# A change to a kernel

A Trainium2 kernel in raw Bass. Each change is traced through the code before it is run; then its result is given, and at the end why.

## The inputs

From the reference program:

~~~python
kernel_name = 'mk_seq_postln_d1_jaxref_r8_668b85'
~~~

The reference program's inputs, by name, type and shape:

~~~text
L0_attn_x: float32 [1, 2048, 128]
L0_attn_q_proj_weight: float32 [128, 128]
L0_attn_k_proj_weight: float32 [128, 128]
L0_attn_v_proj_weight: float32 [128, 128]
L0_attn_o_proj_weight: float32 [128, 128]
L0_ffn_ln1_w: float32 [128]
L0_ffn_ln1_b: float32 [128]
L0_ffn_w_qkv: float32 [128, 384]
L0_ffn_w_proj: float32 [128, 128]
L0_ffn_ln2_w: float32 [128]
L0_ffn_ln2_b: float32 [128]
L0_ffn_gate_w: float32 [128, 8]
L0_ffn_gate_b: float32 [8]
L0_ffn_w1: float32 [8, 128, 512]
L0_ffn_w2: float32 [8, 512, 128]
~~~

## The kernel

This version passes the check below. Parts that the changes do not touch are left out, as marked.

~~~python
from contextlib import ExitStack
import numpy as np
import concourse.bass as bass
from concourse import mybir
ALU = mybir.AluOpType
ACT = mybir.ActivationFunctionType
AX = mybir.AxisListType
F32 = mybir.dt.float32
BF16 = mybir.dt.bfloat16
F32R = mybir.dt.float32r
U32 = mybir.dt.uint32
I32 = mybir.dt.int32
S = 2048
D = 128
H = 16
DK = D // H
E = 8
HID = 4 * D
EPS = 1e-5
THETA = 10000.0
P = 128
NP = 2
ROWS = NP * NP * DK
BLK = 512
NB = S // BLK
TB = BLK // P
G = 4
HG = H // G
PAIRS = H // 2
SCALE = float(1.0 / np.sqrt(DK))
VW = DK + 1
# ... lines 32 to 35 left out
RDMA = 16 * HG
SHIFT = {1: 0.0, 2: 58.0}
OVER = 72.0
BELOW = 66.0
TS = 32
# ... lines 41 to 48 stand in the diff
PREP_AT = (
# ... lines 50 to 56 stand in the diff
def steps_of(causal, qb):
    return TB * (qb + 1) if causal else S // P
def run_list():
    found, t = [], 0
    for a in (1, 2):
        for qb in range(NB):
# ... lines 63 to 67 left out
            for g, k0, k1 in spans:
                found.append(dict(a=a, qb=qb, g=g, k0=k0, k1=k1, t0=t, at=at, n=len(found), closes=k1 == T, opens=k0 == 0,
                                  last=g == G - 1, turn=((a - 1) * NB + qb) * G + g))
                t, at = t + k1 - k0, at + k1 - k0
# ... lines 72 to 74 left out
    return [r for r in RUNS if (r["a"], r["qb"]) == (a, qb)]
def first_step(a, qb):
    return runs_in(a, qb)[0]["t0"] if qb < NB else RUNS[-1]["t0"] + S // P if a == 2 else first_step(2, 0)
def side_order(at, turn, down):
    ops = [(at[r], "up", r) for r in range(ROUNDS)]
# ... lines 80 to 88 stand in the diff
def build(nc, xT_d, x_d, wa_d, wo_d, wqkv_d, wproj_d, ln1w_d, ln1b_d, ln2w_d, ln2b_d, gw_d, gb_d,
          w1_d, w2_d, cos_d, sin_d, ident_d, blk_d, cmask_d, iota_d, kc_d, out_d):
    ctx = ExitStack()
    with ctx:
        def sb(name, shape, dt=F32):
            return ctx.enter_context(nc.sbuf_tensor(name, shape, dt))
        def sem(name):
            return ctx.enter_context(nc.semaphore(name))
        KA = sb("key_rows", [P, G * S], F32R)
        QA = sb("query_rows", [P, 2 * G * BLK], F32R)
        QS = sb("query_rows_apart", [P, P], F32R)
# ... lines 100 to 103 left out
        W1 = parts[:, 0:half_parts]
        stage = parts[:, half_parts:half_parts + 7 * HID].rearrange("p (g n) -> p g n", n=HID)
        V = sb("values", [P, (S // P) * H * VW])
        V2 = sb("values_2", [P, (S // P) * H * VW])
        Pr = sb("probs", [P, 2, HG, BLK])
# ... lines 109 to 114 left out
        W2 = early[:, S:3 * S]
# ... lines 116 to 129 left out
        tg = sqk[:, 0:4 * BLK].bitcast(F32).rearrange("p (n t) -> p n t", n=2)
        zb = sb("z_rows", [P, TB, D])
        att = sb("attn_rows", [P, TB, D])
        hT = sb("h_cols", [P, BLK])
        yb = wa[:, 0:TB * D].rearrange("p (i d) -> p i d", i=TB)
        xg = [early[:, 2 * BLK:3 * BLK], qa[:, :]]
# ... lines 136 to 141 stand in the diff
            at = t * TS
            return sorted_cols(at // BLK)[:, at % BLK:at % BLK + TS]
        ident = sb("ident", [P, P])
        blkf = sb("blk_f", [P, H])
        blk = sb("blk", [P, H], BF16)
        before = sb("before", [P, P])
        ln = sb("ln_wb", [P, 4])
        gw = sb("gate_w", [P, E])
        gb = sb("gate_b", [P, E])
        iota = sb("iota", [P, E])
# ... lines 152 to 182 left out
        dest, owner = ints[:, 0:TB], ints[0:1, 16:16 + NT]
# ... lines 184 to 187 left out
        ps = ctx.enter_context(nc.psum_tensor("ps", [P, 8, BLK], F32))
        sums, ps7 = ps[:, 6, :], ps[:, 7, :]
        ps7r = ps7.rearrange("p (i d) -> p i d", i=TB)
        ld_a, ld_w, ld_x, ld_e, ld_c = (sem(n) for n in ("ld_a", "ld_w", "ld_x", "ld_e", "ld_cmask"))
        ld_b = [sem(f"ld_b{b}") for b in range(NB)]
        ld_m, ld_k, z_clear = sem("ld_m"), sem("ld_k"), sem("z_clear")
        init, zeros_set = sem("init"), sem("zeros_set")
        dch, pch = sem("dve_chain"), sem("pool_chain")
        S_set, exp, pv, evac_done, recip, pt, normed, cut_done, cut_seen = (
            sem(n) for n in ("scores", "exp", "values_mm", "sums_taken", "recip", "turned", "normed", "cut", "cut_seen"))
        att_set, post_t, post_e, post_p, post_x = (sem(n) for n in ("att_set", "post_t", "post_e", "post_p", "post_x"))
        diag_set, bound_mm, bound_taken, ok_set, ok_mm, flag = (
            sem(n) for n in ("bound_diag_set", "bound_mm", "bound_taken", "ok_set", "ok_mm", "flag"))
        A = {}
        for a in (1, 2):
            s = {}
            for n in ("q_proj", "k_proj", "v_proj", "q_taken", "k_taken", "v_taken", "q_split", "k_split",
                      "sq_q", "sq_k", "nk_mm", "nk_max", "nq_mm", "nq_taken"):
                s[n] = sem(f"a{a}_{n}")
            for n in ("staged", "scored", "masked", "max", "exp", "turned", "copied", "summed", "unit", "att"):
                s["gen_" + n] = sem(f"a{a}_gen_{n}")
            A[a] = s
        k_out = [sem(f"k_out{b}") for b in range(NB)]
        q_out = [sem(f"q_out{b}") for b in range(NB)]
        k_rows = [sem(f"k_rows{b}") for b in range(NB)]
        k_early = [sem(f"k_rows_early{g}") for g in range(G)]
        k_late, mask_free, gen_passed = sem("k_rows_late"), sem("cmask_free"), sem("general_passed")
        q_rows = [sem(f"q_rows{n}") for n in range(2)]
        for n in ("k_sum", "q_sum", "q_cut"):
            A[1][n] = sem(f"a1_{n}")
        z, zT, hTs, kbd, low_mm, low_taken = (
# ... lines 219 to 225 stand in the diff
        def side_bank(b, k):
            return 7 if b < NB - 1 else 7 - k % 4
        def score_banks(t, p):
            at = 2 * ((2 * t + p) % SLOTS)
            return ps[:, at:at + 2, :]
        KAv = KA[:, :].rearrange("p (g t) -> p g t", g=G)
        QAv = QA[:, :].rearrange("p (s g t) -> p s g t", s=2, g=G)
        kaf, qaf = KAv.bitcast(F32), QAv.bitcast(F32)
        values_of = {1: V, 2: V2}
        Vv, V2v = (t[:, :].rearrange("p (k h w) -> p k h w", h=H, w=VW) for t in (V, V2))
        def rounded(p3, b):
            return p3[:, b, 0, :].bitcast(F32R)
        def run_step(r, n):
            causal, kt = r["a"] == 1, r["k0"] + n
            cut = causal and kt >= r["qb"] * TB
            done = sum(TB for q in RUNS[:r["n"]] if q["a"] == 1)
            return dict(r=r, t=r["t0"] + n, kt=kt, lo=(kt % TB) * P if cut else 0,
                        cut=2 * (done + kt % TB) + 1 if cut else None, start=n == 0, stop=kt == r["k1"] - 1)
        block = ctx.enter_context(nc.Block())
        @block.sync
        def _(sp):
# ... lines 247 to 265 left out
            def rows_in(rows, scratch, a, g0, g1, t0, t1, done):
                src = scratch[a - 1].rearrange("i j d (g f) t -> f (i j d) g t", f=HG)
                for f in range(HG):
                    sp.dma_start(rows[f * ROWS:(f + 1) * ROWS], src[f, :, g0:g1, t0:t1]).then_inc(done, 16)
# ... lines 270 to 300 left out
            def scored(a, b):
                sp.wait_ge(S_set, 2 * first_step(a, b + 1))
# ... lines 303 to 314 left out
            for g, r in enumerate(runs_in(1, NB - 1)):
                sp.wait_ge(S_set, 2 * (r["t0"] + S // P))
# ... lines 317 to 324 left out
            sp.dma_start(W1.rearrange("p (e n) -> p e n", e=E), w1_d.rearrange("e p n -> p e n")).then_inc(ld_m, 16)
# ... lines 326 to 346 left out
        def _(pe):
            def mm(out, l, r, start=True, stop=True):
                return nc.tensor.matmul(out, l, r, start=start, stop=stop, skip_group_check=True)
            def turned(out, rows, m=P):
                for i in range(TB):
                    last = nc.tensor.transpose(out[0:m, i * P:(i + 1) * P], rows(i), ident[:, :])
                return last
            def project1(b):
# ... lines 355 to 357 left out
                for n in (2, 3, 0, 1):
                    name = "q" if n < 2 else "k"
                    pe.wait_ge(s[name + "_taken"], b)
                    mm(ps[:, n, :], wa[:, n * D:(n + 1) * D], src).then_inc(s[name + "_proj"], 1)
                pe.wait_ge(s["v_taken"], b)
                for i in range(TB):
                    last = mm(ps[:, 4, i * D:(i + 1) * D], src[:, i * P:(i + 1) * P], wa[:, 4 * D:5 * D])
                last.then_inc(s["v_proj"], 1)
# ... lines 366 to 369 left out
            def project2_keys(b):
# ... lines 371 to 373 left out
                mm(ps7, wqkv[:, D:2 * D], hT[:, :]).then_inc(s["k_proj"], 1)
            def project2_queries(b):
# ... lines 376 to 378 left out
                mm(ps7, wqkv[:, 0:D], hT[:, :]).then_inc(s["q_proj"], 1)
            def project2_values(b):
# ... lines 381 to 383 left out
                for i in range(TB):
                    last = mm(ps[:, 7, i * D:(i + 1) * D], hT[:, i * P:(i + 1) * P], wqkv[:, 2 * D:3 * D])
                last.then_inc(s["v_proj"], 1)
            def key_norms(a, b):
# ... lines 388 to 396 left out
                mm(ps[0:H, 7, :], blk[:, :], sq[:, 1, :]).then_inc(s["nk_mm"], 1)
            def query_norms(a, b):
# ... lines 399 to 409 left out
                mm(ps[0:H, 6 if a == 1 else 7, :], blk[:, :], sq[:, 0, :]).then_inc(s["nq_mm"], 1)
            def lows(b, i):
# ... lines 412 to 416 left out
                mm(ps7, sq[:, 2, i * P:(i + 1) * P], kblk[:, :]).then_inc(low_mm, 1)
            def bounds(a, *after):
# ... lines 419 to 421 left out
                mm(ps[:, 7, 0:H], onesf[0:H, :], kdg[:, :]).then_inc(bound_mm, 1)
            def count_ok(a, *after):
# ... lines 424 to 426 left out
                mm(ps[0:1, 7, 0:1], oks[:, 1:2], onesf[:, 0:1]).then_inc(ok_mm, 1)
# ... lines 428 to 436 left out
            def general(a, qb, steps):
                s = A[a]
                banks, older = general_tiles(a, qb)
                vals = values_of[a]
                units = HG * G * TB
                if qb == 0:
                    pe.wait_ge(flag, a)
                    bad[a] = pe.value_load(flags[0:1, a - 1:a], min_val=0, max_val=P)
                with pe.If(bad[a] != 0):
                    pe.wait_ge(exp, 2 * steps + 2)
                    with pe.Fori(0, G) as g:
                        with pe.Fori(0, TB) as i:
                            with pe.Fori(0, HG) as hh:
                                pe.wait_ge(s["gen_staged"], g * (TB * HG) + i * HG + hh + (qb * units + 1))
                                for c in range(banks):
                                    last = mm(ps[:, c, :], QS[:, :], KA[:, bass.ds(g * S + c * BLK, BLK)])
                                last.then_inc(s["gen_scored"], 1)
                                for c in range(banks):
                                    seen = (g * (TB * HG) + i * HG + hh) * banks + (older * units + c + 1)
                                    pe.wait_ge(s["gen_exp"], seen)
                                    turned(ps[:, c, :], lambda j: gen_p[:, j * P:(j + 1) * P]).then_inc(s["gen_turned"], 1)
                                    pe.wait_ge(s["gen_copied"], seen)
                                    for j in range(TB):
                                        last = mm(ps[:, 4, 0:VW], gen_pT[:, j * P:(j + 1) * P],
                                                  vals[:, bass.ds(g * (HG * VW) + hh * VW + (c * TB + j) * H * VW, VW)],
# ... lines 462 to 478 stand in the diff
                pe.wait_ge(exp, 2 * t + p + 3)
                if step["cut"] is not None:
                    pe.wait_ge(cut_done, step["cut"] + p)
                if step["start"] and p == 0 and r["n"]:
                    pe.wait_ge(evac_done, r["n"])
                for odd in range(2):
                    first = max(0, (lo - odd + 1) // 2)
                    if first > 1:
                        continue
                    for hh in range(2):
                        h = 2 * p + hh
                        at = 32 * (2 * odd + hh)
                        w = vals[:, step["kt"], r["g"] * HG + h, :]
                        src = Pr[:, t % 2, h, :].rearrange("k (j o q) -> k j o q", o=2, q=P)[:, first:, odd, :]
                        last = mm(sums[at:at + VW, 2 * p * P + first * P:2 * (p + 1) * P], w, src,
                                  start=step["start"] and p == 0, stop=step["stop"])
                last.then_inc(pv, 1)
            def turn(r, after):
                pe.wait_ge(evac_done, r["n"] + 1)
                turn_taken()
                if after is not None:
                    pe.wait_ge(*after)
                turned(ps7, lambda i: accs[:, i * P:(i + 1) * P]).then_inc(pt, 1)
                turns[0] = r["turn"] + 1
            def post_turn(n):
                pe.wait_ge(att_set, n + 1)
                turned(ps7, lambda i: att[:, i, :]).then_inc(post_t, 1)
            def post_project(n):
                pe.wait_ge(post_e, n + 1)
                for i in range(TB):
                    last = mm(ps[:, 7, i * D:(i + 1) * D], attT[:, i * P:(i + 1) * P], (wo if n < NB else wproj)[:, :])
                last.then_inc(post_p, 1)
# ... lines 511 to 517 left out
            def m_gate(b):
                pe.wait_ge(m_h, b + 1)
                for i in range(TB):
                    last = mm(ps[:, 7, i * E:(i + 1) * E], hT[:, i * P:(i + 1) * P], gw[:, :])
                last.then_inc(m_g, 1)
            def m_ranks(b):
# ... lines 524 to 532 stand in the diff
                for r in range(4 * n, min(ROUNDS, 4 * n + 4)):
                    last = nc.tensor.transpose(ps[:, side_bank(b, k), r % 4 * P:(r % 4 + 1) * P], zsl[:, r, :], ident[:, :])
# ... lines 535 to 543 stand in the diff
                side_free(b, k)
                for c in range(TB):
                    last = nc.tensor.transpose(ps[:, side_bank(b, k), c * P:(c + 1) * P], xg[r % 2][:, c * P:(c + 1) * P], ident[:, :])
# ... lines 547 to 587 stand in the diff
                    freed += [(at, m_taken, b * OPS + k + 1) for k, (at, _, _) in enumerate(IN_SHADE)]
                    if b:
                        freed = [(0, m_taken, b * OPS)] + freed
                    return freed
                s, b, at = A[2], n - 1, PREP_AT[n - 1]
                freed += [(at[0], hTs, n)]
                freed += [(p, s[name], n) for p, name in zip(at[1:6], ("k_taken", "q_taken", "v_taken", "nk_max", "nq_taken"))]
                freed += [(p, low_taken, LOWS * b + i + 1) for i, p in enumerate(at[6])]
                if b == NB - 1:
                    freed += [(BOUND2_AT, bound_taken, 2), (OK2_AT, flag, 2)]
                return freed
            def side_of(a, qb):
# ... lines 600 to 606 stand in the diff
                    for k, (at, name, r) in enumerate(IN_SHADE):
                        todo[at] = [lambda k=k, name=name, r=r: side_op[name](b, k, r)]
                    return todo
                b, at = n - 1, PREP_AT[n - 1]
                ops = (z_turn, project2_keys, project2_queries, project2_values, lambda b: key_norms(2, b), lambda b: query_norms(2, b))
                for p, f in zip(at, ops):
                    todo[p] = [lambda f=f: f(b)]
                for i, p in enumerate(at[6]):
                    todo[p] = [lambda i=i: lows(b, i)]
                if b == NB - 1:
                    todo[BOUND2_AT] = [lambda: bounds(2, low_taken, LOWS * NB)]
                    todo[OK2_AT] = [lambda: count_ok(2, bound_taken, 2)]
                return todo
# ... lines 620 to 623 left out
            query_norms(1, 0)
            for b in range(1, NB):
                if b + 1 < NB:
                    project1(b + 1)
                key_norms(1, b)
# ... lines 629 to 644 stand in the diff
            post_project(2 * NB - 1)
            m_turn(b)
            m_gate(b)
            m_ranks(b)
            for k, (_, name, r) in enumerate(AT_END):
                side_op[name](b, k, r)
        @block.scalar
        def _(act):
            def exps(step):
                r, t, lo = step["r"], step["t"], step["lo"]
                for p in range(2):
                    act.wait_ge(pv, 2 * t + p + 5)
                    act.wait_ge(S_set, 2 * t + p + 1)
                    nc.scalar.activation(Pr[:, t % 2, 2 * p:2 * p + 2, lo:BLK], score_banks(t, p)[:, :, lo:BLK],
                                         ACT.Exp, bias=-SHIFT[r["a"]], scale=SCALE).then_inc(exp, 1)
            bad = {}
            def general(a, qb):
                s = A[a]
                banks, older = general_tiles(a, qb)
                units = HG * G * TB
                if qb == 0:
                    act.wait_ge(flag, a)
                    bad[a] = act.value_load(flags[0:1, a - 1:a], min_val=0, max_val=P)
                with act.If(bad[a] != 0):
                    with act.Fori(0, G) as g:
                        with act.Fori(0, TB) as i:
                            with act.Fori(0, HG) as hh:
                                for c in range(banks):
                                    unit = g * (TB * HG) + i * HG + hh
                                    if c:
                                        act.wait_ge(s["gen_turned"], unit * banks + (older * units + c))
                                    else:
                                        act.wait_ge(s["gen_max"], unit + (qb * units + 1))
                                    nc.scalar.activation(gen_p, ps[:, c, :], ACT.Exp, bias=gen_max[:, 0:1], scale=SCALE
                                                         ).then_inc(s["gen_exp"], 1)
# ... lines 680 to 687 left out
            def tanh(b, r):
                act.wait_ge(m_arg, b * ROUNDS + r + 1)
                nc.scalar.activation(tg[:, r % 2, :], tg[:, r % 2, :], ACT.Tanh,
                                     scale=float(np.sqrt(2.0 / np.pi) * 0.044715)).then_inc(m_tanh, 1)
            def first_parts(b, name, work, p3, n):
# ... lines 693 to 696 left out
                nc.scalar.activation(rounded(p3, b), work[:, :], ACT.Copy)
                nc.scalar.activation(sq[:, n, :], work[:, :], ACT.Square).then_inc(s["sq_k" if n else "q_cut"], 1)
            act.wait_ge(init, 2)
            for b in range(NB):
                first_parts(b, "k", ka, k3, 1)
                first_parts(b, "q", qa, q3, 0)
                act.wait_ge(A[1]["v_proj"], b + 1)
                nc.scalar.activation(Vv[:, b * TB:(b + 1) * TB, :, 0:DK],
                                     ps[:, 4, :].rearrange("p (i h d) -> p i h d", i=TB, h=H),
                                     ACT.Copy).then_inc(A[1]["v_taken"], 1)
# ... lines 707 to 722 stand in the diff
            def link(ins):
                chain[0] += 1
                ins.then_inc(pch, 1)
                pool.wait_ge(pch, chain[0])
# ... lines 727 to 736 left out
            def cut(t, i):
                for p in range(2):
                    pool.wait_ge(exp, t * 2 + (p + 3))
                    pool.sem_inc(cut_seen, 1)
                    at = Pr[:, i % 2, 2 * p:2 * p + 2, i * P:(i + 1) * P]
# ... lines 742 to 746 left out
            def rows_sent(b):
                pool.wait_ge(m_dest, b + 1)
                if b == 0:
                    pool.wait_ge(z_clear, 16 * ROUNDS // 2)
                for i in range(TB):
# ... lines 752 to 758 stand in the diff
                    for n in range(NB):
                        pool.wait_ge(k_out[n], 64)
                for r in range(ROUNDS):
# ... lines 762 to 776 stand in the diff
                for i in range(TB):
                    nc.gpsimd.indirect_dma_start(out=zb[:, i, :], out_offset=None, in_=y_sorted,
                                                 in_offset=bass.IndirectOffsetOnAxis(ap=dest[:, i:i + 1], axis=0)).then_inc(m_back, 16)
            link(nc.gpsimd.memset(V[:, :], 1.0))
# ... lines 781 to 783 left out
            pool.sem_inc(exp, 2)
            for b in range(NB):
                split1(b)
            link(nc.gpsimd.memset(V2[:, :], 1.0))
# ... lines 788 to 797 left out
        def _(dve):
            chain = [0]
            def link(ins):
                chain[0] += 1
                ins.then_inc(dch, 1)
                dve.wait_ge(dch, chain[0])
            tt, ts, copy = nc.vector.tensor_tensor, nc.vector.tensor_scalar, nc.vector.tensor_copy
# ... lines 805 to 827 left out
            def rotate1(b):
# ... lines 829 to 834 left out
                tt(kr[:, :], ps[:, 3, :], sin[:, c], ALU.mult).then_inc(s["k_taken"], 1)
# ... lines 836 to 838 left out
                tt(qr[:, :], ps[:, 1, :], sin[:, c], ALU.mult).then_inc(s["q_taken"], 1)
            def norms1(b):
# ... lines 841 to 843 left out
                tt(sq[:, 2, :], q3[:, b, 0, :], k3[:, b, 0, :], ALU.mult).then_inc(s["sq_q"], 1)
# ... lines 845 to 862 left out
            def bound(a):
# ... lines 864 to 867 left out
                ts(kdg[:, :], ident[0:H, 0:H], u, 1.03, ALU.mult, ALU.mult).then_inc(diag_set, 1)
                dve.wait_ge(bound_mm, a)
                mark(ts(small_u[:, :], ps[:, 7, 0:H], (SHIFT[a] + OVER) / SCALE, None, ALU.is_le), bound_taken, a)
            def check(a):
# ... lines 872 to 875 left out
                ts(oks[:, 1:2], oks[:, 0:1], -1.0, 1.0, ALU.mult, ALU.add).then_inc(ok_set, 1)
# ... lines 877 to 880 left out
            def general(a, qb):
                s = A[a]
                banks, older = general_tiles(a, qb)
                units = HG * G * TB
                each = 3 if a == 1 else 2
                if qb == 0:
                    bad[a] = dve.value_load(flags[0:1, a - 1:a], min_val=0, max_val=P)
                with dve.If(bad[a] != 0):
                    if a == 1:
                        dve.wait_ge(ld_c, 16)
                    dve.wait_ge(z_clear, 16 * ROUNDS // 2)
                    dve.wait_ge(ld_k, 16)
                    dve.wait_ge(q_rows[qb % 2], RDMA * (2 * (a - 1) + qb // 2 + 1))
                    with dve.Fori(0, G) as g:
                        with dve.Fori(0, TB) as i:
                            with dve.Fori(0, HG) as hh:
                                unit = g * (TB * HG) + i * HG + hh
                                chained = unit * each + qb * units * each
                                ts(QS[:, :], QA[:, bass.ds(g * BLK + i * P + qb % 2 * G * BLK, P)].bitcast(F32),
                                   of_head[:, bass.ds(hh, 1)], None, ALU.mult).then_inc(s["gen_staged"], 1)
                                dve.wait_ge(s["gen_scored"], unit + (qb * units + 1))
                                if a == 1:
                                    tt(ps[:, banks - 1, :], ps[:, banks - 1, :], cmask[:, bass.ds(i * -P + 3 * P, BLK)], ALU.add
                                       ).then_inc(s["gen_masked"], 1)
                                    dve.wait_ge(s["gen_masked"], chained + 1)
                                nc.vector.tensor_reduce(gen_max[:, :], ps[:, 0:banks, :], AX.XY, ALU.max).then_inc(s["gen_masked"], 1)
                                dve.wait_ge(s["gen_masked"], chained + (each - 1))
                                ts(gen_max[:, :], gen_max[:, :], -SCALE, None, ALU.mult).then_inc(s["gen_max"], 1)
                                for c in range(banks):
                                    dve.wait_ge(s["gen_turned"], unit * banks + (older * units + c + 1))
                                    copy(gen_pT, ps[:, c, :]).then_inc(s["gen_copied"], 1)
                                dve.wait_ge(s["gen_summed"], unit + (qb * units + 1))
                                nc.vector.reciprocal(gen_rec[:, :], ps[:, 4, DK:VW]).then_inc(s["gen_masked"], 1)
                                dve.wait_ge(s["gen_masked"], chained + each)
                                ts(gen_att[:, bass.ds(i * D + g * (HG * DK) + hh * DK, DK)], ps[:, 4, 0:DK], gen_rec[:, 0:1], None,
                                   ALU.mult).then_inc(s["gen_unit"], 1)
                    dve.wait_ge(s["gen_unit"], (qb + 1) * units)
                dve.sem_inc(gen_passed, 1)
# ... lines 919 to 924 left out
            def evac(r):
                dve.wait_ge(pv, 2 * (LEAD + r["t0"] + r["k1"] - r["k0"]))
                if r["opens"] and r["closes"]:
                    ins = copy(accs[:, :], sums)
                elif r["closes"]:
                    ins = tt(accs[:, :], sums, half[:, r["g"], :], ALU.add)
                else:
                    ins = copy(half[:, r["g"], :], sums)
                ins.then_inc(evac_done, 1)
# ... lines 934 to 963 left out
            def split2(b, due):
# ... lines 965 to 968 left out
                ts(hT[:, :], ps7, ln[:, 0:1], ln[:, 1:2], ALU.mult, ALU.add).then_inc(hTs, 1)
# ... lines 970 to 980 left out
                tt(k3[:, b, 1, :], ka[:, :], k3[:, b, 0, :], ALU.subtract).then_inc(s["k_split"], 1)
                tt(sq[:, 1, :], ka[:, :], ka[:, :], ALU.mult).then_inc(s["sq_k"], 1)
# ... lines 983 to 991 left out
                tt(sq[:, 0, :], qa[:, :], qa[:, :], ALU.mult).then_inc(s["sq_q"], 1)
                tt(q3[:, b, 1, :], qa[:, :], q3[:, b, 0, :], ALU.subtract).then_inc(s["q_split"], 1)
                if b == 0:
                    tt(kblk[:, :].rearrange("p (h t) -> p h t", h=H),
                       k3[:, 0, 0, 0:NSUB].unsqueeze(1).to_broadcast([P, H, NSUB]),
                       blk[:, :].unsqueeze(2).to_broadcast([P, H, NSUB]), ALU.mult).then_inc(kbd, 1)
# ... lines 998 to 1006 left out
            def route(b):
# ... lines 1008 to 1010 left out
                ts(hT[:, :], ps7, ln[:, 2:3], ln[:, 3:4], ALU.mult, ALU.add).then_inc(m_h, 1)
# ... lines 1012 to 1040 left out
                link(tt(sums_of, ntile.unsqueeze(1).to_broadcast([P, 2 * E, E]), tri, ALU.mult))
                link(nc.vector.tensor_reduce(ends, sums_of, AX.X, ALU.add))
                link(tt(place, ps[:, 7, 0:TB * E].rearrange("p (i e) -> p i e", e=E),
                        ends[:, 0:E].unsqueeze(1).to_broadcast([P, TB, E]), ALU.add))
                link(tt(place, place, oh[:, :, :], ALU.mult))
                link(nc.vector.tensor_reduce(destf, place, AX.X, ALU.add))
                mark(copy(dest, destf), m_dest, b + 1)
                passed = wide[:, 0:NT * E].rearrange("p (t e) -> p t e", e=E)
                link(tt(passed, ends[:, E:2 * E].unsqueeze(1).to_broadcast([P, NT, E]),
                        numbers.unsqueeze(2).to_broadcast([P, NT, E]), ALU.is_le))
                link(nc.vector.tensor_reduce(tilef, passed, AX.X, ALU.add))
# ... lines 1052 to 1058 stand in the diff
                dve.wait_ge(m_tanh, b * ROUNDS + r + 1)
                x, t = xg[r % 2], tg[:, r % 2, :]
                nc.vector.scalar_tensor_tensor(out=x, in0=t, scalar=1.0, in1=x, op0=ALU.add, op1=ALU.mult
                                               ).then_inc(m_hid, 1)
            def experts(b, order, due):
                for k, (at, name, r) in enumerate(order):
                    if name == "turn":
# ... lines 1066 to 1073 stand in the diff
                        mark(ts(c, side[:, 0:c.shape[1]], ln[:, 2:3], ln[:, 3:4], ALU.mult, ALU.add), m_taken, n)
                    elif name == "up":
                        mark(copy(xg[r % 2], side), m_taken, n)
                        gelu_arg(b, r)
                    elif name == "turn":
                        mark(copy(hTs2[:, :], side), m_taken, n)
                    else:
                        mark(ts(yS[:, r, :], side[:, 0:D], 0.5, None, ALU.mult), m_taken, n)
            def add_experts(b):
                xb = xn[:, b * TB:(b + 1) * TB, :]
                dve.wait_ge(m_back, 16 * TB * (b + 1))
                link(tt(xb, xb, zb[:, :, :], ALU.add))
            def finish(b):
                xb = xn[:, b * TB:(b + 1) * TB, :]
                layernorm(xb, xb).then_inc(m_out, 1)
            def attention(a, qb):
# ... lines 1090 to 1096 stand in the diff
                        events.append((r["at"] + TURN_STEP, lambda: general(a, qb)))
                events.sort(key=lambda e: e[0])
                def due(step):
                    while events and events[0][0] <= step:
                        events.pop(0)[1]()
# ... lines 1102 to 1111 left out
                elif a == 1 or qb == 0:
                    if n == NB:
                        dve.wait_ge(z_clear, 16 * ROUNDS // 2)
                        link(ts(before[:, :], cmask[:, 3 * P:4 * P], 0.0, None, ALU.is_lt))
                        dve.sem_inc(mask_free, 1)
                    due(10)
                    rows_to_h(n - 1, due)
                    split2(n - 1, due)
                    if n == NB:
                        due(BOUND2_AT)
                        bound(2)
                        check(2)
                        due(OK2_AT)
                        take_ok(2)
                else:
# ... lines 1127 to 1133 stand in the diff
                    experts(qb - 1, IN_SHADE, due)
                due(S)
            nc.vector.memset(half[:, 0, 0:2 * D], 0.0).then_inc(zeros_set, 1)
            nc.vector.memset(sums, 0.0)
            link(nc.vector.memset(onesf[:, :], 1.0))
# ... lines 1139 to 1163 left out
def kernel(**inputs):
# ... lines 1165 to 1201 left out
    for name, a in given.items():
        a = np.ascontiguousarray(a)
        arrays[f"in_{name}"] = a
        args.append(nc.dram_tensor(f"in_{name}", a.shape, mybir.dt.from_np(a.dtype), kind="ExternalInput").ap())
# ... lines 1206 to 1209 left out
~~~

## The check

Each version is built for the chip and then run in the instruction-level simulator with its race detector on. The run must end, and the outputs must be finite and agree with the reference within bounds. A version can fail by a data race, a semaphore race, a deadlock, NaN or inf, wrong values, a read of memory that it has not written, or a refusal by the build. The simulator fills memory that was never written with NaN and refuses most reads of bytes that still belong to an earlier tile.

## Change 1, to the kernel above

~~~diff
--- before.py
+++ after.py
@@ -41,8 +41,8 @@
 NT = 24
 ROUNDS = NT * TS // P
 SORTED = NT * TS
-UP_AT = (26, 32, 38, 44, 50, 56)
-SORTED_AT = (24, 25)
+UP_AT = (24, 30, 36, 42, 48, 54)
+SORTED_AT = (21, 22)
 TANH_AT = {at + 2: r for r, at in enumerate(UP_AT)}
 SLOTS = 3
 TURN_STEP = 3
@@ -50,7 +50,7 @@
     (13, 14, 15, 17, 20, 21, (22, 24, 26, 28)),
     (13, 17, 19, 21, 23, 25, (28, 32, 36, 40)),
     (14, 17, 20, 22, 24, 26, (28, 32, 36, 40)),
-    (13, 14, 16, 18, 20, 22, (25, 26, 29, 30)),
+    (15, 16, 18, 20, 22, 23, (25, 26, 29, 30)),
 )
 BOUND1_AT, OK1_AT = 1, 9
 BOUND2_AT, OK2_AT = 38, 42
@@ -80,9 +80,16 @@
     ops += [(at[r] + turn, "turn", r) for r in range(ROUNDS)]
     ops += [(at[r] + down, "down", r) for r in range(ROUNDS)]
     return [(SORTED_AT[n], "sorted", n) for n in range(2)] + sorted(ops)
-IN_SHADE = side_order(UP_AT, 5, 7)
+IN_SHADE = side_order(UP_AT, 4, 7)
 AT_END = side_order(tuple(30 + 6 * r for r in range(ROUNDS)), 8, 13)
 OPS = len(IN_SHADE)
+def taken(b, name, r):
+    if b < NB - 1:
+        return b * OPS + 1 + [(n, q) for _, n, q in IN_SHADE].index((name, r))
+    order = [(n, q) for _, n, q in AT_END]
+    return b * OPS + sum(n != "up" for n, _ in order[:order.index((name, r)) + 1])
+def issued(b, name, r):
+    return b * OPS + 1 + [(n, q) for _, n, q in (IN_SHADE if b < NB - 1 else AT_END)].index((name, r))
 def general_tiles(a, qb):
     banks = qb + 1 if a == 1 else NB
     return banks, sum(b + 1 if a == 1 else NB for b in range(qb))
@@ -136,6 +143,16 @@
         hTs2 = ka
         w1s = [stage[:, g, :] for g in range(4)]
         w2s = [stage[:, 4 + g, :] for g in range(3)] + [early[:, 3 * BLK:4 * BLK]]
+        def w2_of(b, r):
+            if b < NB - 1 or r % 2 == 0:
+                return w2s
+            return [V[:, g * HID:(g + 1) * HID] for g in range(4)]
+        def w1_of(b, r):
+            if b < NB - 1 or r == 3:
+                return w1s
+            if r == 2:
+                return [V2[:, g * HID:(g + 1) * HID] for g in range(4)]
+            return [Pr[:, r % 2, g, :] for g in range(4)]
         def sorted_cols(n):
             return hT[:, :] if n == 0 else early[:, SORTED:SORTED + SORTED - BLK]
         def slots(t):
@@ -219,7 +236,7 @@
             sem(n) for n in ("a2_z", "a2_zT", "a2_hT", "k_blockdiag_set", "low_mm", "low_taken"))
         m_z, m_zT, m_h, m_g, m_oh, m_rank, m_dest, m_owner = (
             sem(f"m_{n}") for n in ("z", "zT", "h", "g", "oh", "rank", "dest", "owner"))
-        m_w1, m_w2 = sem("m_w1_staged"), sem("m_w2_staged")
+        m_w1, m_w2, m_x = sem("m_w1_staged"), sem("m_w2_staged"), sem("m_x_taken")
         m_sent, m_sorted, m_side, m_taken, m_arg, m_tanh, m_hid, m_stored, m_back, m_out, m_done = (
             sem(f"m_{n}") for n in ("rows_sent", "rows_sorted", "side_mm", "side_taken", "tanh_arg", "tanh", "hid",
                                     "y_stored", "y_back", "out", "done"))
@@ -462,17 +479,16 @@
                                                   c == j == 0, c == banks - 1 and j == TB - 1)
                                 last.then_inc(s["gen_summed"], 1)
                     pe.wait_ge(s["gen_unit"], (qb + 1) * units)
-            def scores(step):
+            def scores(step, p):
                 r, t = step["r"], step["t"]
-                for p in range(2):
-                    if 2 * t + p:
-                        pe.wait_ge(exp, 2 * t + p)
-                    for hh in range(2):
-                        rows = slice((2 * p + hh) * ROWS, (2 * p + hh + 1) * ROWS)
-                        last = mm(score_banks(t, p)[:, hh, step["lo"]:BLK],
-                                  KAv[rows, r["g"], step["kt"] * P:(step["kt"] + 1) * P],
-                                  QAv[rows, r["qb"] % 2, r["g"], step["lo"]:BLK])
-                    last.then_inc(S_set, 1)
+                if 2 * t + p:
+                    pe.wait_ge(exp, 2 * t + p)
+                for hh in range(2):
+                    rows = slice((2 * p + hh) * ROWS, (2 * p + hh + 1) * ROWS)
+                    last = mm(score_banks(t, p)[:, hh, step["lo"]:BLK],
+                              KAv[rows, r["g"], step["kt"] * P:(step["kt"] + 1) * P],
+                              QAv[rows, r["qb"] % 2, r["g"], step["lo"]:BLK])
+                last.then_inc(S_set, 1)
             def values(step, p):
                 r, t, lo = step["r"], step["t"], step["lo"] // P
                 vals = Vv if r["a"] == 1 else V2v
@@ -524,9 +540,16 @@
                 pe.wait_ge(m_oh, b + 1)
                 mm(ps[:, 7, 0:(TB + 1) * E], onesf[:, :], small[:, 0:(TB + 1) * E], True, False)
                 mm(ps[:, 7, 0:TB * E], before[:, :], oh[:, :, :].rearrange("p i e -> p (i e)"), False, True).then_inc(m_rank, 1)
-            def side_free(b, k, needs=0):
+            def side_free(b, k, needs=None):
                 turn_taken()
-                pe.wait_ge(m_taken, b * OPS + (k if b < NB - 1 else max(k - 3, needs)))
+                if b < NB - 1:
+                    pe.wait_ge(m_taken, b * OPS + k)
+                    return
+                for name, r in ([AT_END[k - 4][1:]] if k >= 4 else []) + ([needs] if needs else []):
+                    if name == "up":
+                        pe.wait_ge(m_x, r + 1)
+                    else:
+                        pe.wait_ge(m_taken, taken(b, name, r))
             def m_sorted_turn(b, k, n):
                 pe.wait_ge(m_sorted, 16 * (b + 1))
                 side_free(b, k)
@@ -535,9 +558,9 @@
                 last.then_inc(m_side, 1)
             def m_up(b, k, r):
                 pe.wait_ge(m_w1, 4 * (b * ROUNDS + r + 1))
-                side_free(b, k, 2)
+                side_free(b, k, ("sorted", 1))
                 for g in range(4):
-                    last = mm(ps[g * TS:(g + 1) * TS, side_bank(b, k), :], slots(4 * r + g), w1s[g])
+                    last = mm(ps[g * TS:(g + 1) * TS, side_bank(b, k), :], slots(4 * r + g), w1_of(b, r)[g])
                 last.then_inc(m_side, 1)
             def m_hid_turn(b, k, r):
                 pe.wait_ge(m_hid, b * ROUNDS + r + 1)
@@ -547,41 +570,52 @@
                 last.then_inc(m_side, 1)
             def m_down(b, k, r):
                 pe.wait_ge(m_w2, 4 * (b * ROUNDS + r + 1))
-                side_free(b, k, 1 + [(n, q) for _, n, q in AT_END].index(("turn", r)))
+                side_free(b, k, ("turn", r))
                 for c in range(TB):
                     for g in range(4):
                         last = mm(ps[g * TS:(g + 1) * TS, side_bank(b, k), 0:D], hTs2[:, c * P + g * TS:c * P + (g + 1) * TS],
-                                  w2s[g][:, c * P:(c + 1) * P], c == 0, c == TB - 1)
+                                  w2_of(b, r)[g][:, c * P:(c + 1) * P], c == 0, c == TB - 1)
                 last.then_inc(m_side, 1)
             side_op = dict(sorted=m_sorted_turn, up=m_up, turn=m_hid_turn, down=m_down)
-            def run(r, side, freed, old):
-                mine = [run_step(r, n) for n in range(r["k1"] - r["k0"])]
+            late = []
+            def late_values(newest):
+                closed = False
+                while late and 2 * late[0][0]["t"] + late[0][1] <= newest - 3:
+                    step, p = late[0]
+                    if closed and step["start"] and p == 0 and newest <= 2 * step["t"] + 3:
+                        break
+                    values(step, p)
+                    closed = step["stop"] and p == 1
+                    late.pop(0)
+            def run(r, side, freed, old, since):
                 keys_there(r)
-                for n, step in enumerate(mine):
-                    pos = r["at"] + n
-                    scores(step)
-                    if n == 0 and old:
-                        values(old[-2], 1)
-                        values(old[-1], 0)
-                    elif n == 1 and old:
-                        values(old[-1], 1)
-                    elif n == 2:
-                        values(mine[0], 0)
-                    if n >= 2:
-                        values(mine[n - 2], 1)
-                        values(mine[n - 1], 0)
-                    if n == TURN_STEP and old and old[-1]["r"]["closes"]:
-                        turn(old[-1]["r"], next((c[1:] for c in reversed(freed) if c[0] < pos), None))
-                    if n == TURN_STEP and r["last"]:
-                        general(r["a"], r["qb"], step["t"] + 1)
-                    for f in side.get(pos, ()):
-                        f()
-                return mine
+                for n in range(r["k1"] - r["k0"]):
+                    step, pos = run_step(r, n), r["at"] + n
+                    turning = n == TURN_STEP and old is not None and old["closes"]
+                    due = turning or pos in side
+                    for p in range(2):
+                        scores(step, p)
+                        late.append((step, p))
+                        since += 1
+                        if since == 1 and due:
+                            if turning:
+                                turn(old, next((c[1:] for c in reversed(freed) if c[0] < pos), None))
+                            for f in side.get(pos, ()):
+                                f()
+                            since, due = 0, False
+                        if n == TURN_STEP and r["last"] and p == 1:
+                            late_values(2 * step["t"] + p)
+                            general(r["a"], r["qb"], step["t"] + 1)
+                            since = 0
+                        if since == 2:
+                            late_values(2 * step["t"] + p)
+                            since = 0
+                return since
             def freed_in(a, qb):
                 n = (a - 1) * NB + qb
                 if n == 0:
                     return [(BOUND1_AT, bound_taken, 1), (OK1_AT, flag, 1)]
-                freed = [(7, post_x, n)]
+                freed = [(6, post_x, n)]
                 if a == 2 and qb:
                     b = qb - 1
                     freed += [(13, m_dest, b + 1)]
@@ -600,7 +634,7 @@
                 n = (a - 1) * NB + qb
                 if n == 0:
                     return {BOUND1_AT: [lambda: bounds(1, A[1]["nk_max"], NB)], OK1_AT: [lambda: count_ok(1, bound_taken, 1)]}
-                todo = {5: [lambda: post_turn(n - 1)], 7: [lambda: post_project(n - 1)]}
+                todo = {5: [lambda: post_turn(n - 1)], 6: [lambda: post_project(n - 1)]}
                 if a == 2 and qb:
                     b = qb - 1
                     todo.update({10: [lambda: m_turn(b)], 11: [lambda: m_gate(b)], 13: [lambda: m_ranks(b)]})
@@ -629,16 +663,15 @@
                 query_norms(1, b)
             for name in ("k_taken", "q_taken", "v_taken", "nk_max", "nq_taken"):
                 pe.wait_ge(A[1][name], NB)
-            mine = None
+            old, since = None, 0
             for a in (1, 2):
                 for qb in range(NB):
                     pe.wait_ge(q_rows[qb % 2], RDMA * (2 * (a - 1) + qb // 2 + 1))
                     side, freed = side_of(a, qb), freed_in(a, qb)
                     for r in runs_in(a, qb):
-                        mine = run(r, side, freed, mine)
-            values(mine[-2], 1)
-            values(mine[-1], 0)
-            values(mine[-1], 1)
+                        since = run(r, side, freed, old, since)
+                        old = r
+            late_values(2 * (old["t0"] + S // P) + 2)
             turn(RUNS[-1], None)
             b = NB - 1
             post_turn(2 * NB - 1)
@@ -707,16 +740,24 @@
             for a in (1, 2):
                 for qb in range(NB):
                     attention(a, qb)
+            b = NB - 1
+            def stage_up(r):
+                for g in range(4):
+                    e = act.value_load(owner[0:1, 4 * r + g:4 * r + g + 1], min_val=0, max_val=E - 1)
+                    nc.scalar.activation(w1_of(b, r)[g], W1[:, bass.ds(e * HID, HID)], ACT.Copy).then_inc(m_w1, 1)
             act.wait_ge(m_owner, NB)
+            for r in range(4):
+                stage_up(r)
             for r in range(ROUNDS + 1):
                 if r < ROUNDS:
-                    if r:
-                        act.wait_ge(m_side, (NB - 1) * OPS + 1 + [(n, q) for _, n, q in AT_END].index(("up", r - 1)))
-                    for g in range(4):
-                        e = act.value_load(owner[0:1, 4 * r + g:4 * r + g + 1], min_val=0, max_val=E - 1)
-                        nc.scalar.activation(w1s[g], W1[:, bass.ds(e * HID, HID)], ACT.Copy).then_inc(m_w1, 1)
+                    k = [q[1:] for q in AT_END].index(("up", r))
+                    act.wait_ge(m_side, issued(b, "up", r))
+                    nc.scalar.activation(xg[r % 2], ps[:, side_bank(b, k), :], ACT.Copy)
+                    nc.scalar.activation(tg[:, r % 2, :], ps[:, side_bank(b, k), :], ACT.Square).then_inc(m_x, 1)
                 if r:
-                    tanh(NB - 1, r - 1)
+                    tanh(b, r - 1)
+                if 1 <= r < ROUNDS - 3:
+                    stage_up(r + 3)
         @block.gpsimd
         def _(pool):
             chain = [0]
@@ -752,7 +793,6 @@
                     nc.gpsimd.indirect_dma_start(out=z_sorted, out_offset=bass.IndirectOffsetOnAxis(ap=dest[:, i:i + 1], axis=0),
                                                  in_=zb[:, i, :], in_offset=None).then_inc(m_sent, 16)
             def rows_back(b):
-                order = [(n, q) for _, n, q in (IN_SHADE if b < NB - 1 else AT_END)]
                 pool.wait_ge(m_owner, b + 1)
                 if b == 0:
                     pool.wait_ge(ld_m, 16 * (1 + E))
@@ -762,15 +802,16 @@
                     mine = [pool.value_load(owner[0:1, t:t + 1], min_val=0, max_val=E - 1) for t in range(4 * r, 4 * r + 4)]
                     if b < NB - 1:
                         if r:
-                            pool.wait_ge(m_side, b * OPS + 1 + order.index(("up", r - 1)))
+                            pool.wait_ge(m_side, issued(b, "up", r - 1))
                         for g, e in enumerate(mine):
                             nc.gpsimd.tensor_copy(w1s[g], W1[:, bass.ds(e * HID, HID)]).then_inc(m_w1, 1)
-                    if r:
-                        pool.wait_ge(m_side, b * OPS + 1 + order.index(("down", r - 1)))
+                    ago = 1 if b < NB - 1 else 2
+                    if r >= ago:
+                        pool.wait_ge(m_side, issued(b, "down", r - ago))
                     for g, e in enumerate(mine):
-                        nc.gpsimd.tensor_copy(w2s[g], W2[:, bass.ds(e * HID, HID)]).then_inc(m_w2, 1)
+                        nc.gpsimd.tensor_copy(w2_of(b, r)[g], W2[:, bass.ds(e * HID, HID)]).then_inc(m_w2, 1)
                 for r0, r1 in ((0, 4), (4, ROUNDS)):
-                    pool.wait_ge(m_taken, b * OPS + 1 + order.index(("down", r1 - 1)))
+                    pool.wait_ge(m_taken, taken(b, "down", r1 - 1))
                     nc.gpsimd.dma_start(y_sorted[r0 * P:r1 * P, :].rearrange("(r p) d -> p r d", p=P), yS[:, r0:r1, :]
                                         ).then_inc(m_stored, 16)
                 pool.wait_ge(m_stored, 32 * (b + 1))
@@ -1052,7 +1093,8 @@
                 mark(ts(owner, tilef[0:1, :], float(E - 1), None, ALU.min), m_owner, b + 1)
             def gelu_arg(b, r):
                 x, t = xg[r % 2], tg[:, r % 2, :]
-                link(tt(t, x, x, ALU.mult))
+                if b < NB - 1:
+                    link(tt(t, x, x, ALU.mult))
                 nc.vector.scalar_tensor_tensor(out=t, in0=t, scalar=1.0 / 0.044715, in1=x, op0=ALU.add, op1=ALU.mult
                                                ).then_inc(m_arg, 1)
             def gelu(b, r):
@@ -1066,8 +1108,12 @@
                         due(at - 1)
                         gelu(b, r)
                     due(at)
-                    n = b * OPS + k + 1
-                    dve.wait_ge(m_side, n)
+                    if name == "up" and b == NB - 1:
+                        dve.wait_ge(m_x, r + 1)
+                        gelu_arg(b, r)
+                        continue
+                    n = taken(b, name, r)
+                    dve.wait_ge(m_side, issued(b, name, r))
                     side = ps[:, side_bank(b, k), :]
                     if name == "sorted":
                         c = sorted_cols(r)
@@ -1090,7 +1136,7 @@
                 events = []
                 for r in runs_in(a, qb):
                     end = r["at"] + r["k1"] - r["k0"]
-                    events.append((end + 1, lambda r=r: evac(r)))
+                    events.append((end + 1.5, lambda r=r: evac(r)))
                     if r["closes"] and not r["last"]:
                         events.append((end + TURN_STEP, lambda r=r: norm(r["turn"])))
                     if r["last"]:
@@ -1127,7 +1173,6 @@
                     if qb >= 2:
                         add_experts(qb - 2)
                     route(qb - 1)
-                    due(17)
                     if qb >= 2:
                         finish(qb - 2)
                     due(19)
~~~

### Trace

1. Hunks in order.
 - UP_AT, SORTED_AT and the last PREP_AT row move. IN_SHADE's turn offset goes 5 to 4.
 - `taken`/`issued` give m_taken and m_side values.
 - `w2_of`/`w1_of` put tail weights in V, V2 and Pr.
 - Semaphore `m_x` is added.
 - `scores` works by half step, and `side_free` takes names.
 - `m_up`/`m_down` read the new buffers.
 - `late_values` and `run` reorder PE. post_project moves 7 to 6.
 - The tail uses `late_values`.
 - ACT stages W1 ahead and does the copy and square.
 - Pool waits for down r-2 in the tail.
 - DVE skips "up" in the tail, evac sits at end+1.5, and `due(17)` goes.

2. Positions. Up 24,30,36,42,48,54; turn 28,34,40,46,52,58; down 31,37,43,49,55,61; sorted 21,22. `todo[at] = [...]` would drop an op on a repeat, and none repeats; 5, 6, 10, 11, 13 are free too. The new PREP row 15,16,18,20,22,23,25,26,29,30 with 38 and 42 is distinct.

3. Numbering halves u=2t+p: exp starts at 2. scores(u) waits exp>=u, so exps(u-3) is done, the last user of slot u%3. Exps(u) waits pv>=u+5. Evac's formula gives a base of 2*LEAD, and the Pr reuse distance puts it at 8 (the lines of LEAD are left out), so exps(u) needs values(u-4). Values(u) needs exps(u). Hence scores(u) needs values(u-7).

4. Can PE starve itself? late_values(u) issues up to u-3. Largest gap between calls: values at u (p=0), side at u+1 (p=1), side at u+2 (p=0 of the next position), u+3 makes since 1, u+4 makes since 2. Scores(u+4) needs values(u-3), which the call at u issued, with nothing to spare. Three positions in a row (13,14,15) starting from since 0: sides x0, x3, x4, values x2, x6. The gap is again 4, so it holds.

5. The `break` withholds values(v) when newest is v+3, n=1, p=1. Would a gap of 4 follow? A gap of 4 starts at p=0; from p=1 a side at n=2 p=0 leads to values at u+3=v+6. Scores(v+6) needs values(v-1), already issued. No cycle. At n=3, `general` waits exp 2*steps+2, that is exps(2t+1), needing values(2t-3); late_values(2t+1) has issued 2t-2.

6. Evac at end+1.5. With v0 the first half of the new run, values(v0) waits evac_done and can be issued at the earliest at n=2 p=0, with since 2. Any side op of n=1 was then issued at p=0, before it. DVE takes the n=1 side, then evac, then the n=2 side. For run 48: up3 at 48, down3 at 49, evac at 49.5, turn3 at 52. From since 1: values v0, up at v0+1, down at v0+2, values at v0+4; down3 is issued before the wait on evac. From since 0: up v0, values v0+2, down v0+3, values v0+5. Neither blocks. For run 32, evac 33.5 comes before DVE waits for turn1 at 34, whose gelu is executed ahead of it.

7. The turn at n=3 waits evac_done; values(v0-1) needs newest>=v0+2, and a call falls within v0+2..v0+5. The removed `due(17)` would find no event at 17.5; `due(19)` runs it before norm at 19. `finish` between them shows only a layernorm.

8. Final drain: `late_values(2 * (old["t0"] + S // P) + 2)` reaches index 2*(t0+16)-1, the last half.

9. Tail order with k: sorted 0,1; up0 2; up1 3; turn0 4; up2 5; down0 6; turn1 7; up3 8; down1 9; turn2 10; up4 11; down2 12; turn3 13; up5 14; down3 15; turn4 16; down4 17; turn5 18; down5 19. Banks 7-k%4. For k>=4 `AT_END[k - 4]` is awaited: down0 waits m_x>=1 (up0), turn1 waits m_x>=2, up3 waits turn0's m_taken. For k=0 bank 7: m_sorted follows rows_sent, which waits m_dest, set after DVE read `place`. Bank 6 is free after the last evac; banks 5 and 4 after the last exps, which values awaited.

10. m_taken in the tail: 60 at the start, then sorted0 61, sorted1 62, turn0 63, down0 64. `taken` counts non-up ops and DVE skips up with `continue`, so marks agree. Pool's wait for down 3 uses the same function.

11. xg[r%2] on ACT: up2 (k=5) follows turn0 (k=4), the last reader of xg[0]; up3 (8) follows turn1 (7); up4 and up5 likewise. The Trainium skill's TensorE page says matmuls complete in program order, so m_side covers those transposes. tg[r%2]: turn(r-2) waited m_hid, so gelu(r-2) has read it. The copy has no increment, only the square behind it. Is it covered? The PSUM page of the Trainium skill calls ScalarE's queue strict FIFO; that is not by itself a completion claim, but `first_parts` signals a copy and a square in the same shape, though its consumer's wait is not fully printed. This remains a small uncertainty.

12. ACT/DVE/PE cycle? ACT: x0, x1, tanh0, stage4, x2, tanh1, stage5. x2 awaits up2, behind turn0, needing tanh0: issued earlier. DVE: arg0, arg1, gelu0. No circle.

13. Weights. stage 0,1 to Pr, 2 to V2, 3 to w1s; stage 4 overwrites Pr[:,0] after ACT awaited up0 and up1, stage 5 overwrites Pr[:,1] likewise. V and V2 have 16*16*9=2304 columns, four slices need 2048. All default to F32. First writes wait m_owner>=4, behind DVE's last evac and hence the last values reads. m_w1 from Pool is complete for b<3 by then, so no second incrementer is loose. V is written by Pool at r=1; w2s at r=2 waits down0, V at r=3 waits down1. hTs2: turn1 (7) after down0 (6), turn2 (10) after down1 (9), turn5 (18) after down4 (17).

14. In the shade, Pool: w2(1) waits down0 at 31, w1(2) follows, up2 is at 36. tanh0 runs at ACT step 26, turn0 at 28: exps through 26 need scores already issued.

15. Left out: the DVE positions that produce post_e for post_project at 6, and the `due` calls inside split2. An ACT copy placed after exps(6) would block, but no printed line shows it.

16. Printed lines close each cycle and reuse. The riskiest access is ACT's write of xg/tg for round r, closed by `act.wait_ge(m_side, issued(b, "up", r))`; the tightest schedule is the gap of 4, closed by the call at u. Residual danger is a deadlock in unseen positions. Forecast: it passes.

Verdict before the run: it passes the check (chance of passing: 77 in 100).

### Result

The version passed the check. It also gave the right result on a Trainium2 chip.

## Why change 1 passed

A near version was refused by the build:

~~~text
AssertionError: matmul with a register-addressed operand needs every operand at partition 0; out starts at partition 32
  line 355, in build: @block.tensor
  line 678, in _: side_op[name](b, k, r)
  line 558, in m_up: last = mm(ps[g * TS:(g + 1) * TS, side_bank(b, k), :], slots(4 * r + g), w)
  line 358, in mm: return nc.tensor.matmul(out, l, r, start=start, stop=stop, skip_group_check=True)
~~~

From that version to this one (the hunks that bear on the fault; 3 others are left out):

~~~diff
--- before.py
+++ after.py
@@ -145,5 +145,13 @@
         w2s = [stage[:, 4 + g, :] for g in range(3)] + [early[:, 3 * BLK:4 * BLK]]
         def w2_of(b, r):
-            return w1s if b == NB - 1 and r % 2 else w2s
+            if b < NB - 1 or r % 2 == 0:
+                return w2s
+            return [V[:, g * HID:(g + 1) * HID] for g in range(4)]
+        def w1_of(b, r):
+            if b < NB - 1 or r == 3:
+                return w1s
+            if r == 2:
+                return [V2[:, g * HID:(g + 1) * HID] for g in range(4)]
+            return [Pr[:, r % 2, g, :] for g in range(4)]
         def sorted_cols(n):
             return hT[:, :] if n == 0 else early[:, SORTED:SORTED + SORTED - BLK]
@@ -549,12 +557,9 @@
                     last = nc.tensor.transpose(ps[:, side_bank(b, k), r % 4 * P:(r % 4 + 1) * P], zsl[:, r, :], ident[:, :])
                 last.then_inc(m_side, 1)
-            owners = []
             def m_up(b, k, r):
-                if b < NB - 1:
-                    pe.wait_ge(m_w1, 4 * (b * ROUNDS + r + 1))
+                pe.wait_ge(m_w1, 4 * (b * ROUNDS + r + 1))
                 side_free(b, k, ("sorted", 1))
                 for g in range(4):
-                    w = w1s[g] if b < NB - 1 else W1[:, bass.ds(owners[4 * r + g] * HID, HID)]
-                    last = mm(ps[g * TS:(g + 1) * TS, side_bank(b, k), :], slots(4 * r + g), w)
+                    last = mm(ps[g * TS:(g + 1) * TS, side_bank(b, k), :], slots(4 * r + g), w1_of(b, r)[g])
                 last.then_inc(m_side, 1)
             def m_hid_turn(b, k, r):
@@ -673,6 +680,4 @@
             m_gate(b)
             m_ranks(b)
-            pe.wait_ge(m_owner, NB)
-            owners += [pe.value_load(owner[0:1, t:t + 1], min_val=0, max_val=E - 1) for t in range(NT)]
             for k, (_, name, r) in enumerate(AT_END):
                 side_op[name](b, k, r)
@@ -737,4 +742,11 @@
                     attention(a, qb)
             b = NB - 1
+            def stage_up(r):
+                for g in range(4):
+                    e = act.value_load(owner[0:1, 4 * r + g:4 * r + g + 1], min_val=0, max_val=E - 1)
+                    nc.scalar.activation(w1_of(b, r)[g], W1[:, bass.ds(e * HID, HID)], ACT.Copy).then_inc(m_w1, 1)
+            act.wait_ge(m_owner, NB)
+            for r in range(4):
+                stage_up(r)
             for r in range(ROUNDS + 1):
                 if r < ROUNDS:
@@ -745,4 +757,6 @@
                 if r:
                     tanh(b, r - 1)
+                if 1 <= r < ROUNDS - 3:
+                    stage_up(r + 3)
         @block.gpsimd
         def _(pool):
~~~

The easiest place to break was how the last block's `m_up` gets its expert weights. The matmul writes `ps[g * TS:(g + 1) * TS, ...]`, so with `TS = 32` the outputs for g = 1, 2, 3 start at partitions 32, 64, 96. The near version fed it `W1[:, bass.ds(owners[4 * r + g] * HID, HID)]`, an address held in a register. The build refused it: "matmul with a register-addressed operand needs every operand at partition 0; out starts at partition 32". That rule comes from the message.

Here `m_up` reads `w1_of(b, r)[g]`, a static slice. The register stays in `stage_up`, an ACT copy whose printed operands are whole-tile slices from partition 0. PE waits `m_w1` for every block.

The staging buffers of the last block's up weights are free: ACT's first writes to them follow `act.wait_ge(m_owner, NB)`. Rounds 0 to 3 use `Pr[:, 0]`, `Pr[:, 1]`, V2 and `w1s`. Rounds 4 and 5 reuse Pr after ACT has waited for up0 and up1. PE never starves: the longest gap between `late_values` calls is 4 halves, and scores(u+4) needs values(u-3), just issued at u. That count takes LEAD as 4, which is not printed. The near version also differs in three hunks that are not printed; the refusal says nothing about those.

The trace in hindsight. Step 13 with steps 3 to 5 carried the forecast, closing buffer reuse and starvation. No step tested a register-addressed matmul operand against its output partition, the near version's fault; step 13 checked dtype, size and order only. Step 6 is false in "up3 at 48" and "turn3 at 52": `UP_AT` gives up4 at 48 and turn4 at 52, while up3 is at 42 and turn3 at 46. Its "Any side op of n=1 was then issued at p=0" holds for the case it speaks of, values(v0) at n=2 p=0, and not for every one: from since 0 its own list has down at v0+3, which is n=1 p=1, and values at v0+5. The schedules it lists afterwards recount correctly. Step 3 rested on the left-out LEAD, step 15 on unseen positions. The pass settles the doubts of steps 11 and 15 for the simulator; the chip run shows a right result only.

To carry over. When a matmul with outputs at partitions 32, 64 or 96 gets its weights by a run-time index, check that its operands have static addresses; where the register is used in a staging copy instead, check when each staging buffer is free.
